# A change to a kernel

A Trainium2 kernel in raw Bass. Each change is traced through the code before it is run; then its result is given, and at the end why.

## The inputs

From the reference program:

~~~python
kernel_name = 'mk_macaron_d1_jaxref_r8_b4f904'
~~~

The reference program's inputs, by name, type and shape:

~~~text
L0_attn_u: float32 [8, 512, 128]
L0_attn_WA: float32 [128, 128]
L0_attn_WB: float32 [128, 128]
L0_attn_WAf: float32 [128, 128]
L0_attn_WBf: float32 [128, 128]
L0_attn_w1: float32 [1, 128]
L0_attn_w2: float32 [1, 128]
L0_attn_b: float32 [1]
L0_attn_Wc: float32 [1, 128]
L0_ffn_centroids: float32 [64, 128]
L0_ffn_expert_biases: float32 [64]
L0_ffn_Ws_up: float32 [128, 64]
L0_ffn_Ws_down: float32 [64, 128]
L0_ffn_W_up: float32 [64, 128, 64]
L0_ffn_W_down: float32 [64, 64, 128]
~~~

## The kernel

This version passes the check below. Parts that the changes do not touch are left out, as marked.

~~~python
from contextlib import ExitStack
import concourse.bass as bass
from concourse import mybir
B, T, D = 8, 512, 128
E, F, TOPK = 64, 64, 8
P = 128
NB = T // P
R = P // E
NJ = F // R
NT = NJ + 1
RING = 5
SLOTS = -(-NT // RING) * RING
# ... lines 13 to 16 left out
AW = D + 2
# ... lines 18 to 23 left out
LN_EPS = 1e-5
SUM_EPS = 2 * 1e-8
WARM_START, WARM_ROWS = 11, 1
TAKEN = -3.0e38
class Phase:
# ... lines 29 to 39 stand in the diff
    "stat0": (7, 8), "aggr0": 8, "rstd0": 9, "shift0": 10, "norm0_act": 11,
    "v": 11, "v_copy": 14, "wu_hi": (None, None, None, 4, 8, 12, 16, 20),
    "wu_lo": (None, None, None, 7, 11, 15, 19, 23), "wd_hi": (None, 3, 6, 10, 14, 18, 22, 24),
    "wd_lo": (None, 5, 9, 13, 17, 21, 25, 27),
    "late": 2, "late_act": 1,
}
AT_SECOND = {
    "x_t": 27, "x_copy": 27, "x_split": 28, "aff": 29, "sig": 30, "bias": 29, "max": 30, "take": 30,
    "gate": 30, "sum": 30, "inv": 34,
    "y_t": 5, "x1": 6, "stat1": (7, 7), "aggr1": 8, "rstd1": 8, "norm1": (9, 10), "xu": 11, "u_t": 14,
# ... lines 50 to 79 stand in the diff
    "x_t": 27, "x_copy": 27, "x_split": 28, "aff": 29, "sig": 30, "bias": 29, "max": 30, "take": 30,
    "gate": 30, "sum": 30, "inv": 34,
    "y_t": 5, "x1": 6, "stat1": (7, 7), "aggr1": 8, "rstd1": 8, "norm1": (9, 10), "xu": 11, "u_t": 14,
    "u_copy": 14, "attn": 17, "tanh": 18, "gamma": 16, "x2": (19, 19),
    "stat2": (20, 21), "aggr2": 21, "rstd2": 22, "norm2": (23, 23),
    "y": 2,
}
AT_LAST = {
    "y_t": 4,
    "out": 4, "keep": 11, "late": 2,
}
def over_phases(eng, phase):
    phase(Phase(0, 0, AT_FIRST, prep=(0, 0, 1), norm0=1, first=True))
    phase(Phase(1, 1, AT_SECOND, mid=0, norm2=0, prep=(1, 2, 0), keep=0, norm0=2))
    phase(Phase(2, 0, AT_THIRD, prep=(1, 0, 2), mid=1))
    with eng.Fori(2, B - 1) as c:
        phase(Phase(2 * c - 1, 1, AT_STEADY_A, norm2=c - 1, post=c - 2, prep=(c, 2, c - 1), keep=c - 1, norm0=c + 1, use=c - 1))
        phase(Phase(2 * c, 0, AT_STEADY_B, prep=(c, 0, c + 1), mid=c, use=c))
    c = B - 1
    at = {k: v for k, v in AT_STEADY_A.items() if k not in NORM0}
# ... lines 100 to 102 left out
def build(nc, x, route_dram, shared_dram, mix_dram, w_up, w_down, out):
# ... lines 104 to 106 left out
    with ctx:
        def sb(name, shape, dt=fp32, align=32):
            return ctx.enter_context(nc.sbuf_tensor(name, shape, dt, align_bytes=align))
        def sem(name):
            return ctx.enter_context(nc.semaphore(name))
        ROW, TILE = 512 * 4, P * 4
# ... lines 113 to 118 left out
        x_raw = sb("x_raw", [P, T], fp32, ROW)
        cw = [sb(f"cw{q}", [P, T], fp32, ROW) for q in range(2)]
        gated = sb("gated", [P, ORING, T], fp32, ROW)
        sh_low = sb("sh_low", [F, T], fp32, ROW)
        x_in, x_res = sb("x_in", [P, NB, D], fp32, ROW), sb("x_res", [P, NB, D], fp32, ROW)
        x1, x2, x2_kept = (sb(n, [P, NB, D], fp32, ROW) for n in ("x1", "x2", "x2_kept"))
        out_sb = sb("out_sb", [P, NB, D], fp32, ROW)
        normed = [sb(f"normed{k}", [P, NB, D], fp32, ROW) for k in range(3)]
        xu = sb("xu", [P, NB, D], fp32, ROW)
        y_sb = sb("y_sb", [P, T], fp32, ROW)
        SU, SD, SW = 0, P, 2 * P
# ... lines 130 to 135 left out
        e0, e1 = sb("e0", [P, P], fp32, TILE), sb("e1", [P, P], fp32, TILE)
        zeros_r = sb("zeros_r", [P, P], fp32r, TILE)
        mix = sb("mix", [P, BC + 2], fp32, TILE)
        u_mid = sb("u_mid", [P, T + 2], fp32, TILE)
        ident, ce_raw, bias_b = route[:, 0:P], route[:, P:P + E], route[:, P + E:P + 2 * E]
        wb_sb, wbf_sb, b_col = mix[:, 0:P], mix[:, P:2 * P], mix[:, BC:BC + 1]
        b_half = sb("b_half", [P, 1])
        neg_half = sb("neg_half", [P, NB])
        neg_mean, half_rstd = sb("neg_mean", [P, NB]), sb("half_rstd", [P, NB])
        stats = [sb(f"stats{k}", [P, NB, 6]) for k in range(3)]
        mv = [sb(f"mv{k}", [P, NB, 2]) for k in range(3)]
        var_eps = [sb(f"var_eps{k}", [P, NB]) for k in range(3)]
        rstd = [sb(f"rstd{k}", [P, NB]) for k in range(3)]
        th, gamma = sb("th", [P, NB]), sb("gamma", [P, NB])
        sig, biased, taken = sb("sig", [P, NB, E]), sb("biased", [P, NB, E]), sb("taken", [P, NB, E])
        top = sb("top", [P, NB, TOPK])
        w_sel, w_dup = sb("w_sel", [P, NB, E + 1]), sb("w_dup", [P, NB, E, R], fp32, TILE)
# ... lines 153 to 159 stand in the diff
        side = ctx.enter_context(nc.psum_tensor("side", [P, 2 * T], fp32))
        side0, side1 = side[:, 0:T], side[:, T:2 * T]
        att = side[:, :].rearrange("p (n c) -> p n c", c=AS)
        aff = side1.rearrange("p (n d) -> p n d", n=NB)[:, :, 0:E]
        side_rows = [s.rearrange("p (n d) -> p n d", n=NB) for s in (side0, side1)]
        route_in, shared_in, mix_in = sem("route_in"), sem("shared_in"), sem("mix_in")
        wu_in, wd_in = [sem(f"wu_in{i}") for i in range(NPIECE)], [sem(f"wd_in{i}") for i in range(NPIECE)]
        consts_set, v_done, sm_hi_done, sm_lo_done = (sem(s) for s in ("consts_set", "v_done", "sm_hi_done", "sm_lo_done"))
        su_done, sh_moved, sh_added = sem("su_done"), sem("sh_moved"), sem("sh_added")
        half_normed, half_turned = sem("half_normed"), sem("half_turned")
        zeros_set, neg_mean_done, half_copied, half_rstd_done = (sem(n) for n in ("zeros_set", "neg_mean_done", "half_copied", "half_rstd_done"))
        first_scaled, first_cw_half, first_hi_done = sem("first_scaled"), sem("first_cw_half"), sem("first_hi_done")
        v_copied, half_b_done = sem("v_copied"), sem("half_b_done")
        wu_hi_done, wd_hi_done = sem("wu_hi_done"), sem("wd_hi_done")
        wd_lo_done = [sem("wd_lo_done_vector"), sem("wd_lo_done_pool")]
        wu_lo_done = sem("wu_lo_done")
        up_done, silu_done, gate_done, hi_done = (sem(s) for s in ("up_done", "silu_done", "gate_done", "hi_done"))
        lo_done = [sem("lo_done_vector"), sem("lo_done_pool")]
        down_done, y_copied, y_turned = sem("down_done"), sem("y_copied"), sem("y_turned")
        x_in_done, x_res_done, out_stored = sem("x_in_done"), sem("x_res_done"), sem("out_stored")
        stat_done, mv_done = [sem(f"stat_done{k}") for k in range(3)], [sem(f"mv_done{k}") for k in range(3)]
        eps_done, rstd_done = [sem(f"eps_done{k}") for k in range(3)], [sem(f"rstd_done{k}") for k in range(3)]
        norm_done = [sem(f"norm_done{k}") for k in range(3)]
        def pair(name):
            return [sem(f"{name}{q}") for q in range(2)]
        x_turned, x_copied, x_hi_done, x_lo_done = pair("x_turned"), pair("x_copied"), pair("x_hi_done"), pair("x_lo_done")
        aff_done, half_tanh_done = pair("aff_done"), pair("half_tanh_done")
        sig_done, bias_done, top_done, taken_done = pair("sig_done"), pair("bias_done"), pair("top_done"), pair("taken_done")
        sel_done, sum_done, inv_done = pair("sel_done"), pair("sum_done"), pair("inv_done")
        first_dup_done = sem("first_dup_done")
        dup_done, cw_turned, cw_done = pair("dup_done"), pair("cw_turned"), pair("cw_done")
# ... lines 191 to 197 stand in the diff
        def before(t):
            return (0, t) if t >= 0 else (1, t + SLOTS)
        def low_count(ph, t):
            back, t = before(t)
            return NLOW[t % 2] * (ph.p - back) + t // 2 + 1
        def halves(ph, name, t):
            at = ph.at.get(name, ())
# ... lines 205 to 207 left out
            return slice(h * n // 2, (h + 1) * n // 2)
        def hold(eng, s, value):
            eng.wait_ge(s, value)
            if not isinstance(value, int):
# ... lines 212 to 219 stand in the diff
        @block.sync
        def _(sp):
            def rows_of(dram, c):
                return dram[bass.ds(c, 1), :, :].rearrange("o (n p) d -> p (o n) d", p=P)
            def load_x(c, wait=True):
                if wait:
                    sp.wait_ge(norm_done[0], c)
                sp.dma_start(x_in[:, :, :], rows_of(x, c)).then_inc(x_in_done, 16)
            def load_res(c, wait=True):
                if wait:
                    sp.wait_ge(x1_done, c)
                sp.dma_start(x_res[:, :, :], rows_of(x, c)).then_inc(x_res_done, 16)
            def store(c):
                sp.wait_ge(out_done, c + 1)
                sp.dma_start(rows_of(out, c), out_sb[:, :, :]).then_inc(out_stored, 16)
            def load_pieces(i):
# ... lines 236 to 245 stand in the diff
            load_pieces(0)
            load_pieces(1)
            load_x(1)
            sp.dma_start(mix[:, :], mix_dram).then_inc(mix_in, 16)
            load_pieces(2)
            load_pieces(3)
# ... lines 252 to 265 stand in the diff
            turn_weights(2 * B - 3)
            store(B - 2)
            for h in range(2):
                sp.wait_ge(out_done, B + h)
                sp.dma_start(rows_of(out, B - 1)[:, half(h, NB), :], out_sb[:, half(h, NB), :]).then_inc(out_stored, 16)
            sp.wait_ge(out_stored, 16 * (B + 1))
        @block.gpsimd
        def _(pool):
            def rstd_of(k, c):
                hold(pool, mv_done[k], c + 1)
# ... lines 276 to 278 left out
            def x_split(q, n):
                hold(pool, x_copied[q], n + 1)
                nc.gpsimd.tensor_copy(x_hi[q][:, :], x_raw[:, :]).then_inc(x_hi_done[q], 1)
                pool.wait_ge(x_hi_done[q], n + 1)
                nc.gpsimd.tensor_tensor(x_lo[q][:, :], x_raw[:, :], x_hi[q][:, :].bitcast(fp32),
                                        ALU.subtract).then_inc(x_lo_done[q], 1)
            def low_part(ph, t):
                i = t % GRING
# ... lines 287 to 300 stand in the diff
                    pool.wait_ge(first_hi_done, 1)
                else:
                    pool.wait_ge(wu_hi_done, i)
                nc.gpsimd.tensor_tensor(wu_lo[:, js, :], wu_raw[:, js, :], wu_hi[:, js, :].bitcast(fp32),
# ... lines 305 to 314 left out
            def phase(ph):
                for t in range(SLOTS):
                    if (t - 1) % 2 and 0 < t <= NT:
                        low_part(ph, t - 1)
                    if ph.at.get("mix") == t:
                        mix_weights()
                    if t in ph.at.get("wu_lo", ()):
                        split_up(ph.at["wu_lo"].index(t))
                    if t in ph.at.get("wd_lo", ())[VW:]:
                        split_down(ph.at["wd_lo"].index(t))
                    for k, c in ((0, ph.norm0), (1, ph.mid), (2, ph.mid)):
                        if ph.at.get(f"rstd{k}") == t:
# ... lines 327 to 332 stand in the diff
                    if ph.at.get("gamma") == t:
                        hold(pool, tanh_done, ph.mid + 1)
                        nc.gpsimd.tensor_scalar(gamma[:, :], th[:, :], 0.5, 0.5, ALU.mult, ALU.add).then_inc(gamma_done, 1)
                    if ph.at.get("keep") == t:
                        if ph.post is not None:
                            pool.wait_ge(out_done, ph.post + 1)
                        hold(pool, x2_done, ph.keep + 1)
                        nc.gpsimd.tensor_copy(x2_kept[:, :, :], x2[:, :, :]).then_inc(kept_done, 1)
                    if ph.at.get("x_split") == t:
                        x_split(1 - ph.q, ph.prep[0])
# ... lines 343 to 352 left out
            split_up(1)
            pool.wait_ge(first_dup_done, 2)
            split_up(2)
            over_phases(pool, phase)
# ... lines 357 to 363 stand in the diff
                nc.scalar.activation(sig[:, :, :], aff, ACT.Tanh, scale=0.5).then_inc(half_tanh_done[q], 1)
                act.wait_ge(half_tanh_done[q], n + 1)
                nc.scalar.activation(sig[:, :, :], sig[:, :, :], ACT.Copy, bias=1.0).then_inc(sig_done[q], 1)
# ... lines 367 to 375 stand in the diff
                nc.scalar.activation(up[i][:, :], up[i][:, :], ACT.Silu).then_inc(silu_done, 1)
            def move_shared(ph):
                act.wait_ge(up_done, NT * ph.p + 1)
                act.wait_ge(sh_added, ph.p - 1)
                nc.scalar.copy(sh_low[:, :], up[0][F:P, :]).then_inc(sh_moved, 1)
# ... lines 381 to 383 left out
            def high_shared(ph):
                act.wait_ge(silu_done, NT * ph.p + 2)
                nc.scalar.copy(g_hi[0:F, 0, :], up[0][0:F, :]).then_inc(hi_done, 1)
            def up_steps(ph, t):
                if ph.first:
                    silu(ph, t)
                    if t == 1:
                        act.wait_ge(silu_done, 1)
                        nc.scalar.copy(g_hi[:, 0, :], up[0][:, :]).then_inc(hi_done, 1)
# ... lines 393 to 399 left out
            def high_part(ph, t):
                act.wait_ge(gate_done, NJ * ph.p + t)
                src = gated[:, t // 2 % ORING, :] if t % 2 else up[t % RING][:, :]
                nc.scalar.copy(g_hi[:, t % GRING, :], src).then_inc(hi_done, 1)
            def shared_weights():
                nc.scalar.copy(su_both[:, 0:F], sm_hi[:, SU:SU + F].bitcast(fp32)).then_inc(su_done, 1)
# ... lines 406 to 415 stand in the diff
                nc.scalar.copy(e0[:, 0:1], side1[:, 0:1])
                nc.scalar.copy(e1[:, P - 1:P], side1[:, T - 1:T]).then_inc(u_copied, 1)
            def phase(ph):
                if ph.late is not None:
                    for t in range(ph.late_act + 1):
                        up_steps(ph, t)
                    if ph.first:
                        act.wait_ge(first_cw_half, 1)
                        nc.scalar.copy(cw[0][:, half(0, T)], side0[:, half(0, T)])
                        act.wait_ge(cw_turned[0], 1)
                        nc.scalar.copy(cw[0][:, half(1, T)], side1[:, half(1, T)]).then_inc(cw_done[0], 1)
                    else:
                        cw_copy(ph.q, ph.use)
                    if not ph.first:
                        y_copy(ph.p)
                for t in range(SLOTS):
                    if t < NT and (ph.late is None or t > ph.late_act):
# ... lines 433 to 436 left out
                        act.wait_ge(consts_set, 1)
                        shared_weights()
                    if t in ph.at.get("wu_hi", ()):
                        split_up(ph.at["wu_hi"].index(t))
# ... lines 441 to 456 stand in the diff
                        act.wait_ge(x_in_done, 16 * (ph.norm0 + 1))
                        act.wait_ge(shift_done, 1)
                        for m in range(NB):
                            made = nc.scalar.activation(normed[0][:, m, :], x_in[:, m, :], ACT.Identity,
                                                        bias=shift[:, m:m + 1], scale=rstd[0][:, m:m + 1])
                        made.then_inc(norm_done[0], 1)
                    if ph.at.get("tanh") == t:
                        act.wait_ge(att_done, ph.mid + 1)
                        nc.scalar.activation(th[:, :].unsqueeze(2), att[:, :, D:D + 1], ACT.Tanh, bias=b_half[:, :],
                                             scale=0.5).then_inc(tanh_done, 1)
            def split_up(i):
                js = slice(i * JS, (i + 1) * JS)
                act.wait_ge(wu_in[i * NPIECE // NSPLIT], 16)
                nc.scalar.copy(wu_hi[:, js, :], wu_raw[:, js, :]).then_inc(wu_hi_done, 1)
            def split_down(i):
                js = slice(i * JS, (i + 1) * JS)
                act.wait_ge(wd_in[i * NPIECE // NSPLIT], 16)
                nc.scalar.copy(wd_hi[:, js, :], wd_raw[:, js, :]).then_inc(wd_hi_done, 1)
# ... lines 475 to 477 left out
            for m in range(NB):
                made = nc.scalar.activation(normed[0][:, m, :], x_in[:, m, :], ACT.Identity, bias=neg_mean[:, m:m + 1])
                if m == NB // 2 - 1:
                    made.then_inc(half_normed, 1)
            made.then_inc(norm_done[0], 1)
            act.wait_ge(shared_in, 16)
            nc.scalar.copy(sm_hi[:, :], sm_raw[:, :]).then_inc(sm_hi_done, 1)
            act.wait_ge(norm_done[0], 1)
            act.wait_ge(rstd_done[0], 1)
            for m in range(NB):
                made = nc.scalar.activation(normed[1][:, m, :], normed[0][:, m, :], ACT.Copy, scale=rstd[0][:, m:m + 1])
            made.then_inc(first_scaled, 1)
            split_up(1)
            act.wait_ge(x_turned[0], 1)
            nc.scalar.copy(x_hi[0][:, :], up[RING - 1][:, :]).then_inc(x_hi_done[0], 1)
            act.wait_ge(bias_done[0], 1)
            act.wait_ge(half_rstd_done, 1)
            for m in range(NB):
                made = nc.scalar.activation(sig[:, m, :], aff[:, m, :], ACT.Tanh, scale=half_rstd[:, m:m + 1])
            made.then_inc(half_tanh_done[0], 1)
            act.wait_ge(half_tanh_done[0], 1)
            nc.scalar.activation(sig[:, :, :], sig[:, :, :], ACT.Copy, bias=1.0).then_inc(sig_done[0], 1)
# ... lines 500 to 502 left out
            for h in range(2):
                act.wait_ge(down_done, 2 * B * NT)
                act.wait_ge(y_turned, 2 * B - 1)
                nc.scalar.copy(y_sb[:, half(h, T)], y_ps[:, half(h, T)]).then_inc(y_copied, 1)
        @block.vector
        def _(dve):
            def stat(k, c, blocks=range(NB), last=True):
# ... lines 510 to 513 left out
                for n in blocks:
                    made = nc.vector.bn_stats(stats[k][:, n, :], norm_from[k][:, n, :])
                if last:
                    made.then_inc(stat_done[k], 1)
            def aggr(k, c):
                hold(dve, stat_done[k], c + 1)
                for n in range(NB):
                    last = nc.vector.bn_aggr(mv[k][:, n, :], stats[k][:, n, :])
                last.then_inc(mv_done[k], 1)
            def norm(k, c, blocks=range(NB), last=True, part=None):
                dve.wait_ge(rstd_done[k], c + 1)
                for n in blocks:
                    made = nc.vector.tensor_scalar(normed[k][:, n, :], norm_from[k][:, n, :], mv[k][:, n, 0:1],
                                                   rstd[k][:, n:n + 1], ALU.subtract, ALU.mult)
                if last:
                    made.then_inc(norm_done[k], 1)
                elif part is not None:
                    made.then_inc(part, 1)
# ... lines 532 to 535 left out
            def find_top(q, n):
                hold(dve, bias_done[q], n + 1)
                for m in range(NB):
                    last = nc.vector.max(top[:, m, :], biased[:, m, :])
                last.then_inc(top_done[q], 1)
            def take_top(q, n):
                hold(dve, top_done[q], n + 1)
                for m in range(NB):
                    last = nc.vector.match_replace(taken[:, m, :], top[:, m, :], biased[:, m, :], TAKEN)
                last.then_inc(taken_done[q], 1)
            def select(q, n):
                dve.wait_ge(sig_done[q], n + 1)
# ... lines 548 to 556 left out
            def spread(q, n, by_dma):
                dve.wait_ge(inv_done[q], n + 1)
                if by_dma:
                    nc.vector.tensor_tensor(w_norm[:, :, :], w_sel[:, :, 0:E], w_inv[:, :].unsqueeze(2).to_broadcast([P, NB, E]),
                                            ALU.mult).then_inc(dup_done[q], 1)
                    return
                nc.vector.tensor_tensor(*spread_operands, ALU.mult).then_inc(dup_done[q], 1)
            def gate(ph, t):
                i = t % RING
                dve.wait_ge(silu_done, NT * ph.p + t + (ph.first or t > 1))
                nc.vector.tensor_tensor(gated[:, t // 2 % ORING, :] if t % 2 else up[i][:, :], up[i][:, :], cw[ph.q][:, :],
# ... lines 568 to 578 left out
            def add_shared(ph):
                dve.wait_ge(sh_moved, ph.p)
                nc.vector.tensor_tensor(up[0][0:F, :], up[0][0:F, :], sh_low[:, :], ALU.add).then_inc(sh_added, 1)
            def split_low(lo, raw, hi, i, made, done):
                js = slice(i * JS, (i + 1) * JS)
# ... lines 584 to 593 stand in the diff
                n = ph.prep[0] if ph.prep else None
                for t in range(SLOTS):
                    if t == 0 and not ph.first:
                        add_shared(ph)
                    if t == 1:
                        if ph.late is not None:
                            low_part(ph, 0)
                        dve.wait_ge(cw_done[ph.q], ph.use + 1)
                    if t == 2 and ph.late is None:
                        low_part(ph, 0)
                    if 0 < t < NT:
                        gate(ph, t)
                    if t % 2 and 1 < t <= NT:
                        low_part(ph, t - 1)
                    if t in ph.at.get("wd_lo", ())[:VW]:
                        split_low(wd_lo, wd_raw, wd_hi, ph.at["wd_lo"].index(t), wd_hi_done, wd_lo_done[0])
                    if ph.at.get("v_copy") == t:
# ... lines 611 to 615 left out
                    for k, c in ((0, ph.norm0), (1, ph.mid), (2, ph.mid)):
                        blocks, last = halves(ph, f"stat{k}", t)
                        if blocks:
                            stat(k, c, blocks, last)
                        if ph.at.get(f"aggr{k}") == t:
                            aggr(k, c)
                        blocks, last = halves(ph, f"norm{k}", t)
                        if blocks:
                            norm(k, c, blocks, last)
                    if ph.at.get("shift0") == t:
                        dve.wait_ge(rstd_done[0], ph.norm0 + 1)
                        nc.vector.scalar_tensor_tensor(shift[:, :], mv[0][:, :, 0], -1.0, rstd[0][:, :],
                                                       ALU.mult, ALU.mult).then_inc(shift_done, 1)
                    for name, step in (("bias", add_bias), ("max", find_top), ("take", take_top), ("gate", select), ("sum", sum_up), ("inv", invert)):
                        if ph.at.get(name) == t:
                            step(q, n)
                    if ph.at.get("inv") == t:
                        spread(q, n, ph.cw_dma)
# ... lines 634 to 640 stand in the diff
                        dve.wait_ge(gamma_done, ph.mid + 1)
                        dve.wait_ge(xu_done, ph.mid + 1)
                        dve.wait_ge(kept_done, ph.mid)
                        for m in blocks:
                            made = nc.vector.scalar_tensor_tensor(x2[:, m, :], att[:, m, 0:D], gamma[:, m:m + 1], xu[:, m, :],
                                                                  ALU.mult, ALU.add)
# ... lines 647 to 653 stand in the diff
            nc.vector.memset(u_mid[:, T:T + 2], 0.0)
            for edge in (e0, e1):
                nc.vector.memset(edge[:, :], 0.0)
            nc.vector.memset(w_sel[:, :, E:E + 1], SUM_EPS)
# ... lines 658 to 662 left out
            for h in range(2):
                dve.wait_ge(half_turned, h + 1)
                nc.vector.tensor_copy(x_raw[:, half(h, T)], up[2 + h][:, half(h, T)]).then_inc((half_copied, x_copied[0])[h], 1)
            dve.wait_ge(rstd_done[0], 1)
            dve.wait_ge(aff_done[0], 1)
            for m in range(NB):
                made = nc.vector.scalar_tensor_tensor(biased[:, m, :], aff[:, m, :], rstd[0][:, m:m + 1], bias_b[:, :],
                                                      ALU.mult, ALU.add)
            made.then_inc(bias_done[0], 1)
# ... lines 672 to 674 left out
            nc.vector.tensor_tensor(x_lo[0][:, :], up[RING - 1][:, :], x_hi[0][:, :].bitcast(fp32), ALU.subtract).then_inc(x_lo_done[0], 1)
# ... lines 676 to 683 left out
            dve.wait_ge(out_stored, 16 * (B - 1))
            dve.wait_ge(kept_done, B)
            for h in range(2):
                dve.wait_ge(y_turned, 2 * B + h)
                nc.vector.scalar_tensor_tensor(out_sb[:, half(h, NB), :], side_rows[h][:, half(h, NB), :], 0.5,
                                               x2_kept[:, half(h, NB), :], ALU.mult, ALU.add).then_inc(out_done, 1)
        @block.tensor
        def _(pe):
# ... lines 692 to 700 left out
            def turn(dst, src):
                for n in range(NB):
                    last = nc.tensor.transpose(rows(dst, n), src(n), ident[:, :])
                return last
            def turn_x(q, n, k, c):
                pe.wait_ge(norm_done[k], c + 1)
                turn(side1, lambda m: normed[k][:, m, :]).then_inc(x_turned[q], 1)
            def affinity_blocks(blocks):
                for m in blocks:
                    last = nc.tensor.matmul(aff[:, m, :], rows(x_raw, m), ce_raw[:, :], start=True, stop=True)
                return last
            def affinities(q, n):
                pe.wait_ge(x_copied[q], n + 1)
                affinity_blocks(range(NB)).then_inc(aff_done[q], 1)
            def turn_cw(q, n, first=False):
                def block(m):
                    return w_dup[:, m, :, :].rearrange("p e r -> p (e r)")
                if first:
                    for h in range(2):
                        pe.wait_ge(first_dup_done, h + 1)
                        for m in range(h * NB // 2, (h + 1) * NB // 2):
                            last = nc.tensor.transpose(rows((side0, side1)[h], m), block(m), ident[:, :])
                        last.then_inc((first_cw_half, cw_turned[0])[h], 1)
                else:
                    pe.wait_ge(dup_done[q], n + 1 - (q == 0))
                    turn(side0, block).then_inc(cw_turned[q], 1)
            def turn_y(p):
                pe.wait_ge(y_copied, p)
                turn(side0, lambda m: rows(y_sb, m)).then_inc(y_turned, 1)
            def attention(c):
                pe.wait_ge(u_copied, c + 1)
                pe.wait_ge(mix_done, 1)
                for m in range(NB):
# ... lines 734 to 736 left out
                    last = nc.tensor.matmul(o, u_mid[:, a + 1:a + 1 + P], mix[:, A2:A2 + AW], start=False, stop=not edge)
                    if m == 0:
                        last = nc.tensor.matmul(o, e0[:, :], mix[:, I1:I1 + AW], start=False, stop=True)
                    if m == NB - 1:
                        last = nc.tensor.matmul(o, e1[:, :], mix[:, I2:I2 + AW], start=False, stop=True)
                last.then_inc(att_done, 1)
            def up_product(ph, t):
                q, o = ph.q, up[t % RING]
                if ph.first and t == 0:
# ... lines 746 to 748 left out
                    pe.wait_ge(x_lo_done[q], 1)
# ... lines 750 to 757 left out
            def down_product(ph, t):
                made, t = low_count(ph, t), before(t)[1]
                pe.wait_ge(lo_done[t % 2], made)
                i = t % GRING
                if t > 0:
                    last = split_product(y_ps[:, :], (wd_hi[:, t - 1, :], wd_lo[:, t - 1, :]), (g_hi[:, i, :], g_lo[:, i, :]),
                                         False, t == NT - 1)
                else:
                    nc.tensor.matmul(y_ps[:, :], sm_hi[:, SD:SD + D], g_hi[:, i, :], start=True, stop=False)
                    last = nc.tensor.matmul(y_ps[:, :], sm_lo[:, SD:SD + D], g_hi[:, i, :], start=False, stop=False)
                last.then_inc(down_done, 1)
# ... lines 769 to 774 left out
            def phase(ph):
                q = 1 - ph.q
                for t in range(SLOTS):
# ... lines 778 to 780 left out
                    if before(t - LAG)[1] < NT and not (ph.first and t < LAG):
                        if t == LAG:
                            pe.wait_ge(y_copied, ph.p)
# ... lines 784 to 789 left out
                    if t == 0:
                        if ph.first:
                            pe.wait_ge(x_hi_done[0], 1)
                        else:
                            pe.wait_ge(x_lo_done[ph.q], ph.use + 1)
# ... lines 795 to 798 left out
                    if ph.late == t:
                        turn_cw(ph.q, ph.use, ph.first)
                    if ph.at.get("v") == t:
                        pe.wait_ge(mix_in, 16)
                        pe.wait_ge(cw_done[0], 1)
                        nc.tensor.matmul(side0[:, 256:258], wb_sb[:, :], mix[:, I1 + D:I1 + AW], start=True, stop=True)
                        nc.tensor.matmul(side0[:, 258:260], wbf_sb[:, :], mix[:, I2 + D:I2 + AW], start=True, stop=True).then_inc(v_done, 1)
                    if ph.at.get("x_t") == t:
                        turn_x(q, *ph.prep)
# ... lines 808 to 817 stand in the diff
                            pe.wait_ge(v_copied, 2)
                        turn_cw(q, ph.prep[0])
                    if ph.at.get("u_t") == t:
                        if ph.steady_b:
                            pe.wait_ge(sig_done[q], ph.prep[0] + 1)
# ... lines 823 to 828 stand in the diff
            pe.wait_ge(consts_set, 1)
            pe.wait_ge(route_in, 16)
            for h in range(2):
                if h == 0:
                    pe.wait_ge(half_normed, 1)
                else:
                    pe.wait_ge(norm_done[0], 1)
                for m in range(h * NB // 2, (h + 1) * NB // 2):
                    last = nc.tensor.transpose(rows(up[2 + h], m), normed[0][:, m, :], ident[:, :])
                last.then_inc(half_turned, 1)
            pe.wait_ge(half_copied, 1)
            affinity_blocks(range(0, NB // 2))
            pe.wait_ge(x_copied[0], 1)
            affinity_blocks(range(NB // 2, NB)).then_inc(aff_done[0], 1)
            pe.wait_ge(first_scaled, 1)
            turn(up[RING - 1], lambda m: normed[1][:, m, :]).then_inc(x_turned[0], 1)
# ... lines 845 to 848 left out
            pe.wait_ge(out_done, B - 1)
            for h in range(2):
                pe.wait_ge(y_copied, 2 * B + h)
                for m in range(h * NB // 2, (h + 1) * NB // 2):
                    last = nc.tensor.transpose(rows((side0, side1)[h], m), rows(y_sb, m), ident[:, :])
                last.then_inc(y_turned, 1)
# ... lines 855 to 881 left out
~~~

## The check

Each version is built for the chip and then run in the instruction-level simulator with its race detector on. The run must end, and the outputs must be finite and agree with the reference within bounds. A version can fail by a data race, a semaphore race, a deadlock, NaN or inf, wrong values, a read of memory that it has not written, or a refusal by the build. The simulator fills memory that was never written with NaN and refuses most reads of bytes that still belong to an earlier tile.

## Change 1, to the kernel above

~~~diff
--- before.py
+++ after.py
@@ -29,11 +29,12 @@
     def __init__(self, p, q, at, prep=None, norm0=None, mid=None, norm2=None, keep=None, post=None, first=False, use=None):
         self.p, self.q, self.at, self.first, self.late = p, q, at, first, at.get("late")
         self.late_act = at.get("late_act", self.late)
-        self.cw_dma = prep is not None and "cw_pack" in at
+        self.cw_dma, self.x_dma = "cw_pack" in at, prep is not None and "x_t" not in at
+        self.y_dma, self.u_dma = "y_join" in at, "u_join" in at
         self.use = p // 2 if isinstance(p, int) else use
         self.steady_a, self.steady_b = prep is not None and post is not None, prep is not None and mid is not None and norm2 is None
         self.prep, self.norm0, self.mid, self.norm2, self.keep, self.post = prep, norm0, mid, norm2, keep, post
-NORM0 = ("stat0", "aggr0", "rstd0", "norm0")
+NORM0 = ("stat0", "aggr0", "rstd0", "norm0", "x_pack", "x_join")
 AT_FIRST = {
     "x_t": 15, "x_copy": 15, "x_split": 29, "aff": 18, "sig": 21, "bias": 19, "max": 21, "take": 21,
     "gate": 21, "sum": 21, "inv": 28, "cw_t": 33, "cw_copy": 33,
@@ -50,30 +51,29 @@
     "u_copy": 14, "attn": 17, "tanh": 18, "gamma": 16, "x2": (19, 19),
     "stat2": (20, 21), "aggr2": 21, "rstd2": 22, "norm2": (23, 23),
     "y": 2, "mix": 2,
-    "stat0": (11, 12), "aggr0": 13, "rstd0": 13, "norm0": (15, 16),
-    "keep": 26,
+    "stat0": (11, 12), "aggr0": 13, "rstd0": 13, "norm0": (15, 16), "x_pack": (23, 25),
+    "keep": 27,
 }
 AT_THIRD = {
-    "x_t": 4, "x_copy": 4, "x_split": 5, "aff": 7, "sig": 9, "bias": 8, "max": 9, "take": 9,
-    "gate": 9, "sum": 9, "inv": 15, "cw_pack": (15, 17), "cw_copy": 23,
+    "x_join": (1, 3), "x_split": 5, "aff": 7, "sig": 9, "bias": 8, "max": 9, "take": 9,
+    "gate": 9, "sum": 9, "inv": 15, "cw_pack": (17, 21), "cw_join": (25, 27),
     "y_t": 6, "x1": 8, "stat1": (10, 12), "aggr1": 13, "rstd1": 14, "norm1": (16, 18), "xu": 19, "u_t": 22,
     "u_copy": 22, "attn": 25, "tanh": 25, "gamma": 25, "x2": (27, 28),
-    "stat2": (29, 30), "aggr2": 30, "rstd2": 31, "norm2": (33, 34),
+    "stat2": (29, 30), "aggr2": 30, "rstd2": 31, "norm2": (33, 34), "x2_pack": (33, 34),
     "late": 3,
 }
 AT_STEADY_A = {
-    "x_t": 6, "x_copy": 6, "x_split": 9, "aff": 10, "sig": 13, "bias": 11, "max": 13, "take": 13,
-    "gate": 13, "sum": 13, "inv": 21, "cw_pack": (21, 23), "cw_copy": 29,
-    "y_t": 6,
-    "stat0": (20, 22), "aggr0": 24, "rstd0": 25, "norm0": (28, 30),
-    "y": 2, "out": 8, "keep": 11,
+    "x2_join": (1, 3), "x_split": 15, "aff": 9, "sig": 13, "bias": 11, "max": 13, "take": 13,
+    "gate": 13, "sum": 13, "inv": 21, "cw_pack": (21, 23), "cw_join": (29, 31),
+    "y_join": (5, 7), "out": 10, "keep": 13, "y": 2,
+    "stat0": (16, 17), "aggr0": 18, "rstd0": 19, "norm0": (22, 24), "x_pack": (25, 27), "x_join": (33, 34),
 }
 AT_STEADY_B = {
-    "x_t": 1, "x_copy": 1, "x_split": 3, "aff": 6, "sig": 8, "bias": 7, "max": 8, "take": 8,
-    "gate": 8, "sum": 8, "inv": 15, "cw_pack": (15, 17), "cw_copy": 23,
-    "y_t": 6, "x1": 8, "stat1": (10, 12), "aggr1": 13, "rstd1": 14, "norm1": (16, 18), "xu": 19, "u_t": 22,
-    "u_copy": 22, "attn": 25, "tanh": 25, "gamma": 25, "x2": (27, 28),
-    "stat2": (29, 30), "aggr2": 30, "rstd2": 31, "norm2": (33, 34),
+    "x_split": 9, "aff": 5, "sig": 8, "bias": 7, "max": 11, "take": 11,
+    "gate": 12, "sum": 12, "inv": 15, "cw_pack": (25, 26), "cw_join": (29, 30),
+    "y_join": (5, 7), "x1": 7, "stat1": (8, 9), "aggr1": 10, "rstd1": 10, "norm1": (13, 14), "xu": 23, "u_pack": (15, 17), "u_join": (19, 21),
+    "attn": 25, "tanh": 25, "gamma": 25, "x2": (27, 28),
+    "stat2": (29, 30), "aggr2": 30, "rstd2": 31, "norm2": (33, 34), "x2_pack": (33, 34),
     "y": 2,
 }
 AT_MID_PREP = {
@@ -153,7 +153,11 @@
         w_sum, w_inv = sb("w_sum", [P, NB]), sb("w_inv", [P, NB])
         u16 = mybir.dt.uint16
         w_norm = sb("w_norm", [P, NB, E])
-        w_halves, cw_halves = sb("w_halves", [P, NB, 2, P], u16, TILE), sb("cw_halves", [P, NB, 2, P], u16, TILE)
+        w_halves = w_dup[:, :, :, :].rearrange("p n e r -> p (n e r)").bitcast(u16).rearrange("p (h n c) -> p h n c", h=2, n=NB)
+        y_halves = y_sb[:, :].bitcast(u16).rearrange("p (h t) -> p h t", h=2)
+        n_halves = sb("n_halves", [P, 2, NB, P], u16, TILE)
+        cw_turned_halves, n_turned_halves = (sb(n, [P, 2, NB, P], u16, TILE) for n in ("cw_turned_halves", "n_turned_halves"))
+        y_turned_halves = sb("y_turned_halves", [P, 2, NB, P], u16, TILE)
         shift = sb("shift", [P, NB])
         up = [ctx.enter_context(nc.psum_tensor(f"up{i}", [P, T], fp32)) for i in range(RING)]
         y_ps = ctx.enter_context(nc.psum_tensor("y_ps", [P, T], fp32))
@@ -191,7 +195,7 @@
         x1_done, xu_done, u_turned, u_copied = (sem(s) for s in ("x1_done", "xu_done", "u_turned", "u_copied"))
         att_done, tanh_done, gamma_done, mix_done = (sem(s) for s in ("att_done", "tanh_done", "gamma_done", "mix_done"))
         x2_done, kept_done, out_done = sem("x2_done"), sem("kept_done"), sem("out_done")
-        w_packed, cw_moved = sem("w_packed"), sem("cw_moved")
+        w_packed, cw_moved, x_packed, x_moved, x2_packed, x2_moved, u_packed, u_moved, y_moved = (sem(n) for n in ("w_packed", "cw_moved", "x_packed", "x_moved", "x2_packed", "x2_moved", "u_packed", "u_moved", "y_moved"))
         held, power_set, shift_done = sem("held"), sem("power_set"), sem("shift_done")
         norm_from = [x_in, x1, x2]
         norm_from_done = [None, x1_done, x2_done]
@@ -212,8 +216,12 @@
                 eng.sem_inc(held, 1)
         def rows(ap, n):
             return ap[:, n * P:(n + 1) * P]
-        def halves_of(ap, n):
-            return ap.bitcast(u16).rearrange("p (n c h) -> p n h c", n=n, h=2)
+        def words(ap, h):
+            return ap.bitcast(u16).rearrange("p (c h) -> p c h", h=2)[:, :, h]
+        def blocks_of(ap, h):
+            return ap.bitcast(u16).rearrange("p n (d h) -> p n d h", h=2)[:, :, :, h]
+        def plane(halves, h):
+            return halves[:, h, :, :].rearrange("p n c -> p (n c)")
         spread_operands = (w_dup[:, :, :, :], w_sel[:, :, 0:E].unsqueeze(3).to_broadcast([P, NB, E, R]),
                            w_inv[:, :].unsqueeze(2).unsqueeze(3).to_broadcast([P, NB, E, R]))
         block = ctx.enter_context(nc.Block())
@@ -236,10 +244,24 @@
                 js = slice(i * JP, (i + 1) * JP)
                 sp.dma_start(wu_raw[:, js, :], w_up[:, js, :]).then_inc(wu_in[i], 16)
                 sp.dma_start(wd_raw[:, js, :], w_down[:, js, :]).then_inc(wd_in[i], 16)
+            def turn(halves, turned, done):
+                rows_in = halves.rearrange("p h n c -> p (h n c)") if len(halves.shape) == 4 else halves.rearrange("p h t -> p (h t)")
+                sp.dma_start(turned[:, :, :, :].rearrange("p h n c -> p (h n) c"), rows_in, transpose=True).then_inc(done, 16)
             def turn_weights(p):
                 hold(sp, w_packed, p - 1)
-                sp.dma_start(cw_halves[:, :, :, :].rearrange("p n h c -> p (n h) c"), w_halves[:, :, :, :].rearrange("p n h c -> p (n h c)"),
-                             transpose=True).then_inc(cw_moved, 16)
+                turn(w_halves, cw_turned_halves, cw_moved)
+            def turn_x(c):
+                hold(sp, x_packed, c - 1)
+                turn(n_halves[:, :, :, :], n_turned_halves, x_moved)
+            def turn_x2(c):
+                hold(sp, x2_packed, c)
+                turn(n_halves[:, :, :, :], n_turned_halves, x2_moved)
+            def turn_u(c):
+                hold(sp, u_packed, c - 1)
+                turn(n_halves[:, :, :, :], n_turned_halves, u_moved)
+            def turn_y(p):
+                hold(sp, y_copied, p)
+                turn(y_halves, y_turned_halves, y_moved)
             load_x(0, wait=False)
             sp.dma_start(route[:, :], route_dram).then_inc(route_in, 16)
             sp.dma_start(sm_raw[:, :], shared_dram).then_inc(shared_in, 16)
@@ -252,14 +274,22 @@
             load_res(0, wait=False)
             load_x(2)
             load_res(1)
+            turn_x(2)
             turn_weights(2)
             with sp.Fori(2, B - 1) as c:
+                turn_x2(c - 1)
+                turn_y(2 * c - 1)
                 load_x(c + 1)
                 store(c - 2)
                 sp.wait_ge(out_stored, 16 * (c - 1))
                 load_res(c)
                 turn_weights(2 * c - 1)
+                turn_x(c + 1)
+                turn_y(2 * c)
+                turn_u(c)
                 turn_weights(2 * c)
+            turn_x2(B - 2)
+            turn_y(2 * B - 3)
             store(B - 3)
             sp.wait_ge(out_stored, 16 * (B - 2))
             load_res(B - 1)
@@ -287,14 +317,47 @@
                 pool.wait_ge(hi_done, NT * ph.p + t + 1)
                 nc.gpsimd.tensor_tensor(g_lo[:, i, :], gated[:, t // 2 % ORING, :], g_hi[:, i, :].bitcast(fp32),
                                         ALU.subtract).then_inc(lo_done[1], 1)
+            def pack(halves, h, made, words_of, value, done):
+                if h == 0:
+                    hold(pool, made, value)
+                last = nc.gpsimd.tensor_copy(halves[:, h, :, :], words_of)
+                if h == 1:
+                    last.then_inc(done, 1)
             def pack_weights(ph, h):
                 n = ph.prep[0]
-                hold(pool, dup_done[1 - ph.q], n + 1 - (ph.q == 1))
-                halves = w_norm[:, :, :].bitcast(u16).rearrange("p n (e h) -> p n e h", h=2)[:, :, :, h]
-                made = nc.gpsimd.tensor_copy(w_halves[:, :, h, :].rearrange("p n (e r) -> p n e r", r=R),
-                                             halves.unsqueeze(3).to_broadcast([P, NB, E, R]))
+                if h == 0:
+                    hold(pool, dup_done[1 - ph.q], n + 1 - (ph.q == 1))
+                made = nc.gpsimd.tensor_copy(w_halves[:, h, :, :].rearrange("p n (e r) -> p n e r", r=R),
+                                             blocks_of(w_norm[:, :, :], h).unsqueeze(3).to_broadcast([P, NB, E, R]))
                 if h == 1:
                     made.then_inc(w_packed, 1)
+            def join_weights(ph, h):
+                q = 1 - ph.q
+                if h == 0:
+                    hold(pool, cw_moved, 16 * (ph.p - 1))
+                made = nc.gpsimd.tensor_copy(words(cw[q][:, :], h), plane(cw_turned_halves, h))
+                if h == 1:
+                    made.then_inc(cw_done[q], 1)
+            def join_x(q, h, moved, value):
+                if h == 0:
+                    hold(pool, moved, value)
+                made = nc.gpsimd.tensor_copy(words(x_raw[:, :], h), plane(n_turned_halves, h))
+                if h == 1:
+                    made.then_inc(x_copied[q], 1)
+            def join_u(c, h):
+                if h == 0:
+                    hold(pool, u_moved, 16 * (c - 1))
+                made = nc.gpsimd.tensor_copy(words(u_mid[:, 1:T], h), plane(n_turned_halves, h)[:, 1:T])
+                if h == 1:
+                    nc.gpsimd.tensor_copy(e0[:, 0:1].bitcast(u16), n_turned_halves[:, :, 0, 0])
+                    nc.gpsimd.tensor_copy(e1[:, P - 1:P].bitcast(u16), n_turned_halves[:, :, NB - 1, P - 1]).then_inc(u_copied, 1)
+            def join_y(ph, h):
+                dst = out_sb if ph.post is not None else x1
+                if h == 0:
+                    hold(pool, y_moved, 16 * (ph.p - 2))
+                made = nc.gpsimd.tensor_copy(blocks_of(dst[:, :, :], h), y_turned_halves[:, h, :, :])
+                if h == 1:
+                    made.then_inc(y_turned, 1)
             def split_up(i):
                 js = slice(i * JS, (i + 1) * JS)
                 if i == 0:
@@ -327,6 +390,26 @@
                             rstd_of(k, c)
                     if t in ph.at.get("cw_pack", ()):
                         pack_weights(ph, ph.at["cw_pack"].index(t))
+                    if t in ph.at.get("cw_join", ()):
+                        join_weights(ph, ph.at["cw_join"].index(t))
+                    if t in ph.at.get("x_pack", ()):
+                        h = ph.at["x_pack"].index(t)
+                        pack(n_halves, h, norm_done[0], blocks_of(normed[0][:, :, :], h), ph.norm0 + 1, x_packed)
+                    if t in ph.at.get("x_join", ()):
+                        c = ph.norm0 if ph.norm0 is not None else ph.prep[2]
+                        join_x(1, ph.at["x_join"].index(t), x_moved, 16 * (c - 1))
+                    if t in ph.at.get("x2_join", ()):
+                        join_x(0, ph.at["x2_join"].index(t), x2_moved, 16 * ph.prep[2])
+                    if t in ph.at.get("x2_pack", ()):
+                        h = ph.at["x2_pack"].index(t)
+                        pack(n_halves, h, norm_done[2], blocks_of(normed[2][:, :, :], h), ph.mid + 1, x2_packed)
+                    if t in ph.at.get("u_pack", ()):
+                        h = ph.at["u_pack"].index(t)
+                        pack(n_halves, h, norm_done[1], blocks_of(normed[1][:, :, :], h), ph.mid + 1, u_packed)
+                    if t in ph.at.get("u_join", ()):
+                        join_u(ph.mid, ph.at["u_join"].index(t))
+                    if t in ph.at.get("y_join", ()):
+                        join_y(ph, ph.at["y_join"].index(t))
                     if ph.at.get("xu") == t:
                         pool.wait_ge(norm_done[1], ph.mid + 1)
                         nc.gpsimd.tensor_tensor(xu[:, :, :], x1[:, :, :], normed[1][:, :, :], ALU.add).then_inc(xu_done, 1)
@@ -357,7 +440,7 @@
         @block.scalar
         def _(act):
             def x_copy(q, n):
-                act.wait_ge(x_turned[q], n + 1)
+                act.wait_ge(x_turned[q], 1 + (n > 0))
                 nc.scalar.copy(x_raw[:, :], side1).then_inc(x_copied[q], 1)
             def sigmoid(q, n):
                 act.wait_ge(bias_done[q], n + 1)
@@ -367,9 +450,6 @@
             def cw_copy(q, n):
                 act.wait_ge(cw_turned[q], 1 + (n > 0))
                 nc.scalar.copy(cw[q][:, :], side0).then_inc(cw_done[q], 1)
-            def cw_join(ph):
-                act.wait_ge(cw_moved, 16 * (ph.p - 1))
-                nc.scalar.copy(halves_of(cw[1 - ph.q][:, :], NB), cw_halves[:, :, :, :]).then_inc(cw_done[1 - ph.q], 1)
             def silu(ph, t):
                 i = t % RING
                 act.wait_ge(up_done, NT * ph.p + t + 1)
@@ -406,10 +486,14 @@
                 nc.scalar.copy(su_high[:, 0:F], sm_hi[:, SU:SU + F].bitcast(fp32)).then_inc(su_done, 1)
                 act.wait_ge(sm_lo_done, 1)
                 nc.scalar.copy(su_both[:, F:P], sm_lo[:, SU:SU + F].bitcast(fp32)).then_inc(su_done, 1)
-            def y_copy(p):
+            def y_copy(p, by_dma=False):
                 act.wait_ge(down_done, NT * p)
                 act.wait_ge(y_turned, p - 1)
-                nc.scalar.copy(y_sb[:, :], y_ps[:, :]).then_inc(y_copied, 1)
+                if by_dma:
+                    planes = y_ps[:, :].bitcast(u16).rearrange("p (t h) -> p h t", h=2)
+                    nc.scalar.copy(y_halves, planes).then_inc(y_copied, 1)
+                else:
+                    nc.scalar.copy(y_sb[:, :], y_ps[:, :]).then_inc(y_copied, 1)
             def u_copy(c):
                 act.wait_ge(u_turned, c + 1)
                 nc.scalar.copy(u_mid[:, 1:T], side1[:, 1:T])
@@ -441,16 +525,13 @@
                     if t in ph.at.get("wd_hi", ()):
                         split_down(ph.at["wd_hi"].index(t))
                     if ph.at.get("y") == t:
-                        y_copy(ph.p)
+                        y_copy(ph.p, ph.y_dma)
                     if ph.at.get("x_copy") == t:
                         x_copy(1 - ph.q, ph.prep[0])
                     if ph.at.get("sig") == t:
                         sigmoid(1 - ph.q, ph.prep[0])
                     if ph.at.get("cw_copy") == t:
-                        if ph.cw_dma:
-                            cw_join(ph)
-                        else:
-                            cw_copy(1 - ph.q, ph.prep[0])
+                        cw_copy(1 - ph.q, ph.prep[0])
                     if ph.at.get("u_copy") == t:
                         u_copy(ph.mid)
                     if ph.at.get("norm0_act") == t:
@@ -584,10 +665,10 @@
                 dve.wait_ge(made, i + 1)
                 nc.vector.tensor_tensor(lo[:, js, :], raw[:, js, :], hi[:, js, :].bitcast(fp32),
                                         ALU.subtract).then_inc(done, 1)
-            def last_sum(p, c):
+            def last_sum(p, c, y_rows):
                 dve.wait_ge(y_turned, p)
                 dve.wait_ge(kept_done, c + 1)
-                nc.vector.scalar_tensor_tensor(out_sb[:, :, :], side_rows[0], 0.5, x2_kept[:, :, :],
+                nc.vector.scalar_tensor_tensor(out_sb[:, :, :], y_rows, 0.5, x2_kept[:, :, :],
                                                ALU.mult, ALU.add).then_inc(out_done, 1)
             def phase(ph):
                 q = 1 - ph.q
@@ -634,7 +715,7 @@
                     if ph.at.get("x1") == t:
                         dve.wait_ge(y_turned, ph.p)
                         dve.wait_ge(x_res_done, 16 * (ph.mid + 1))
-                        nc.vector.scalar_tensor_tensor(x1[:, :, :], side_rows[0], 0.5, x_res[:, :, :],
+                        nc.vector.scalar_tensor_tensor(x1[:, :, :], x1[:, :, :] if ph.y_dma else side_rows[0], 0.5, x_res[:, :, :],
                                                        ALU.mult, ALU.add).then_inc(x1_done, 1)
                     blocks, last = halves(ph, "x2", t)
                     if blocks:
@@ -647,7 +728,7 @@
                         if last:
                             made.then_inc(x2_done, 1)
                     if ph.at.get("out") == t:
-                        last_sum(ph.p, ph.post)
+                        last_sum(ph.p, ph.post, out_sb[:, :, :] if ph.y_dma else side_rows[0])
             nc.vector.memset(g_hi[:, 0, :].bitcast(fp32), 0.0)
             nc.vector.memset(zeros_r[:, :].bitcast(fp32), 0.0).then_inc(zeros_set, 1)
             nc.vector.memset(u_mid[:, 0:1], 0.0)
@@ -808,10 +889,7 @@
                     if ph.at.get("aff") == t:
                         affinities(q, ph.prep[0])
                     if ph.at.get("y_t") == t:
-                        if ph.steady_a:
-                            pe.wait_ge(x2_done, ph.norm2 + 1)
-                        else:
-                            pe.wait_ge(cw_done[ph.q], ph.use + 1)
+                        pe.wait_ge(cw_done[ph.q], ph.use + 1)
                         turn_y(ph.p)
                     if ph.at.get("cw_t") == t:
                         if ph.first:
@@ -823,6 +901,8 @@
                         pe.wait_ge(norm_done[1], ph.mid + 1)
                         turn(side1, lambda m: normed[1][:, m, :]).then_inc(u_turned, 1)
                     if ph.at.get("attn") == t:
+                        if ph.u_dma:
+                            pe.wait_ge(sig_done[q], ph.prep[0] + 1)
                         attention(ph.mid)
             pe.wait_ge(zeros_set, 1)
             keep_busy(WARM_START, y_ps[:, :], zeros_r[:, :], g_hi[:, 0, :])
~~~

### Trace

1. Hunks in diff order.
- Phase: `cw_dma`, `x_dma`, `y_dma`, `u_dma` are set; `NORM0` gains `x_pack`, `x_join`.
- Schedules: SECOND gains `x_pack`; THIRD and STEADY_A/B trade `x_t`/`x_copy`/`cw_copy` for pack and join slots, STEADY_A also `y_t`, and STEADY_B also `y_t`/`u_t`/`u_copy`. `AT_MID_PREP` is unchanged.
- Buffers: `w_halves` becomes a view of `w_dup`, `y_halves` of `y_sb`; new `n_halves` and three turned buffers, u16 [P,2,4,128].
- Semaphores: `x_packed`, `x_moved`, `x2_*`, `u_*`, `y_moved`.
- SP: `turn_x`, `turn_x2`, `turn_u`, `turn_y`, with new places in its stream.
- Pool: pack and join functions; joins increment `cw_done`, `x_copied`, `u_copied`, `y_turned`.
- ACT: `x_copy` waits `1 + (n > 0)`; `cw_join` removed; `y_copy` gains a u16 form.
- DVE: `last_sum` and x1 take SBUF rows.
- PE: the `x2_done` wait before `turn_y` is dropped; a `sig_done` wait is added before attention.

2. Shapes and legality. `turn` feeds 1024 u16 columns and writes [P,8,128]; block j of the output holds the transpose of columns 128j onward, so `plane(n_turned_halves, h)` is `(n c)`, matching `words(x_raw, h)` at 512 elements. `y_turned_halves[:, h]` is [P,4,128], as is `blocks_of(dst, h)`. `w_dup` is 512 fp32, hence 1024 u16, hence (2,4,128). `y_copy` reads u16 from PSUM on ACT; the Trainium skill's PSUM page allows VectorE and ScalarE to read any dtype at element alignment. The pool joins touch SBUF only, and the transposes are issued from SP (an HWDGE queue) in one stream. Net growth is 4 KiB per partition; the total cannot be formed, as several allocations are left out.

3. Is `n_halves` overwritten while a transpose still reads it? In A, `join_x(0, ...)` waits `x2_moved` at slot 1 before `x_pack` at 25. `join_x(1, ...)` waits `x_moved` at A slot 33 before `u_pack` at B 15. `join_u` waits `u_moved` at 19 before `x2_pack` at 33. Each refill follows a full-count wait on the same engine. `n_turned_halves` is read by each join before the pack whose increment releases the next transpose.

4. Counts for x, with B = 8. `x_packed`: SECOND makes 1, A at c=2 makes 2; `turn_x(2)` holds 1, `turn_x(3)` holds 2. THIRD's join waits 16*(2-1)=16; A at c=2 waits 16*(3-1)=32, the second transpose. `x2_moved`: c=2 waits 16; phase 13 waits 96, met by five loop transposes plus `turn_x2(B - 2)`. `x_copied[1]`: FIRST 1, THIRD 2, A for c=2..6 reaches 7, `AT_MID_PREP`'s `x_copy` makes 8.

5. Counts for y. `join_y` waits `16 * (ph.p - 2)`: phase 3 wants 16, after `turn_y(3)`; phase 13 wants 176, eleven transposes, being ten in the loop and `turn_y(2 * B - 3)`. `y_turned` is raised by PE in phases 1 and 2 and by the pool in 3 to 13, so `y_copy`'s `p - 1` keeps step.

6. Does THIRD's `x_join` overwrite `x_raw` while SECOND's affinities at slot 29 read it? `x_moved` alone does not order that, since `x_pack` was at 23 and 25. The pool's `low_part` for tile 31 waits `hi_done` 65; that high part waits `gate_done`, and DVE's gate 31 follows its bias step at slot 29, which consumes the affinities. ACT's sigmoid at slot 30 waits `bias_done` as well. The order holds.

7. The dropped `x2_done` wait. A's affinities write `side1` after `x_copied[0]`, whose chain is `x2_moved`, `x2_packed`, `norm_done[2]`, hence after x2 read `att`. B's attention waits `sig_done`, covering the last read of `aff`. `out_sb` in `join_y`: SP waits `out_stored` before `load_res(c)`; DVE's x1 waits `x_res_done`, and the pool then waits `norm_done[1]`, all before the next A. These close.

8. SP order for trip c=2: `turn_x2(1)`, `turn_y(3)`, `load_x(3)`, `store(0)`, `load_res(2)`, `turn_weights(3)`, `turn_x(3)`, `turn_y(4)`, `turn_u(2)`, `turn_weights(4)`. The pool reaches x2_join 1, y_join 5, cw_pack 21, x_pack 25, then in B y_join 5, u_pack 15, cw_pack 25. The orders agree, so no cycle forms here.

9. The u path. Who still raises `u_turned`? Only the PE line `turn(side1, lambda m: normed[1][:, m, :]).then_inc(u_turned, 1)`, under `if ph.at.get("u_t") == t`. Before the change SECOND, THIRD, every STEADY_B and `AT_MID_PREP` carried `"u_t"`, giving 1+1+5+1 = 8. Now STEADY_B carries `"u_pack": (15, 17), "u_join": (19, 21)` and no `u_t`; `join_u` increments `u_copied` only. The producers left are phases 1 and 2 plus `AT_MID_PREP`: three increments.

10. Who waits on it? `def u_copy(c): act.wait_ge(u_turned, c + 1)` is context in the diff, unaltered, whereas `x_copy` was rebased to `1 + (n > 0)`. SECOND calls it with mid 0 (wants 1) and THIRD with mid 1 (wants 2); both are met. The five B phases do not call it. `AT_MID_PREP` still has `"u_t": 14, ... "u_copy": 14`. The constructor line for that phase is left out. It is the one that must finish chunk 7's x1 and attention, since the loop's B stops at `mid` = 6, and its other waits use `ph.mid + 1`; so `mid` is B - 1 = 7. ACT then waits `u_turned >= 8`, and the value ends at 3.

11. Can anything lift it? No new line increments `u_turned`, and PE's own turn in that phase gives only the third count. `u_copied` stands at 7 (two ACT copies, five pool joins), and PE's `attention(7)` wants 8. So ACT stops at slot 14 of phase 14, PE stops at slot 17, DVE waits for `silu_done`, and SP for `out_done`. No schedule avoids it.

12. Remaining places. `cw_turned[1]` at `AT_LAST` wants 2 and gets FIRST plus its own. `cw_moved` wants 16*(p-1): THIRD 16, phase 3 32, matching `turn_weights(2)` and `(3)`. `w_dup` is repacked in THIRD after `dup_done[1]`, behind DVE's `cw_done[0]` wait that follows PE's read of it.

13. Weighing: shapes, buffer reuse and the other counts hold, and no unordered access was found. The `u_turned` shortfall is certain given mid 7, and is met in the second-to-last phase. The forecast is a hang with ACT waiting for 8 on a semaphore that reaches 3.

Verdict before the run: it deadlocks (chance of passing: 4 in 100).

### Result

The version failed with a data race.

~~~text
RaceCondition: Single-core race (core 0)
WRITE(x_raw) without proper synchronization with prior op READ(x_raw) which is Pool instruction #72, but this WRITE is only synchronized with Pool instructions through #71.
Prior Instruction I-290 :  PL TensorTensor wait:S[x_hi_done0]>=2 out=[dt.float32r@x_lo0_set:[[512, 128], [1, 512]]] in=[dt.float32@x_raw_set:[[512, 128], [1, 512]], dt.float32@x_hi0_set:[[512, 128], [1, 512]]] op=AluOpType.subtract  update:S[x_lo_done0]++1
Current Instruction I-296 :  PL TensorCopy wait:S[x_moved]>=16 out=[dt.uint16@x_raw_set:[[1024, 128], [2, 512]]] in=[dt.uint16@n_turned_halves_set:[[1024, 128], [1, 512]]] 
~~~

## Trying a fix

Pool TensorCopy I-296, which waits `x_moved` >= 16, is THIRD's `join_x(1, 0, ...)`. It overwrites `x_raw` while Pool's subtraction I-290 (#72), SECOND's `x_split(0, 1)` at slot 28, may still read it. `x_moved` reports a transpose of data packed at slots 23 and 25, before that split; the split's own `x_hi_done` wait reaches only #71. The change moved this write from ACT, behind PE's wait on `x_lo_done`, to Pool. The join needs the subtraction's completion: `x_lo_done[0]` is 2 in THIRD and c + 1 in steady A, which equals the branch's local `c`. The later `x_join` and `x2_join` packs follow their splits. Steps 9 to 11 name another slip: `u_copy` wants 8 where likely only three PE turns count, so it is rebased too.

~~~diff
--- before.py
+++ after.py
@@ -398,4 +398,6 @@
                     if t in ph.at.get("x_join", ()):
                         c = ph.norm0 if ph.norm0 is not None else ph.prep[2]
+                        if ph.at["x_join"].index(t) == 0:
+                            pool.wait_ge(x_lo_done[0], c)
                         join_x(1, ph.at["x_join"].index(t), x_moved, 16 * (c - 1))
                     if t in ph.at.get("x2_join", ()):
@@ -496,5 +498,5 @@
                     nc.scalar.copy(y_sb[:, :], y_ps[:, :]).then_inc(y_copied, 1)
             def u_copy(c):
-                act.wait_ge(u_turned, c + 1)
+                act.wait_ge(u_turned, min(c, 2) + 1)
                 nc.scalar.copy(u_mid[:, 1:T], side1[:, 1:T])
                 nc.scalar.copy(e0[:, 0:1], side1[:, 0:1])
~~~

The join now starts only after the subtraction's own increment, and that increment precedes the wait in Pool's stream, so no cycle forms. The count is 2 in THIRD and 3 to 7 in the loop. `u_copy` is called only with Python integers and asks for 1, 2 and 3, matching the three remaining turns. The risk is a further race among the many moved buffers, or a left-out line that departs from the likely phase arguments. Chance of passing: 57 in 100.

The patched version passed the check.

The run confirms that the two edits together pass; the patched version was not run on a chip. The new wait cures the race as checked. In THIRD it is needed; at A's `x_join` it likely adds no order, since the pack at slots 25 and 27 follows the split at 15. The `u_turned` edit rests on a left-out line for `mid` and no run tested it alone. All of the change is kept.

## Why change 1 failed

The deciding rule is the checker's, from the message: pool program order does not count. Before the change, PE's wait on `x_lo_done` stood in front of ACT's write. The Trainium skill's GPSIMD page places the hazard between different Q7 cores. Here both operands start at partition 0 over 128 partitions, so each core rewrites only what it read itself. By that page only the checker objects to this pair, so on a chip the new wait likely changes no result; no version was run on one.

The trace in hindsight. Step 6 fell short. Its chain for the affinities stands, but it asked only whether `x_join` overwrites `x_raw` "while SECOND's affinities at slot 29 read it" and ended "The order holds". The pool's own reads of `x_raw` in the split at slot 28 were never listed, so "no unordered access was found" in step 13 missed one.

Steps 9 to 11 likely found a second fault: `u_turned` ends at 3 against a wait for 8, if the left-out constructor gives `mid` 7. The patched version has that wait rebased to 3, and no run showed the hang or tested the edit alone. The race lies in phase 2, long before phase 14, so the forecast of a deadlock failed because the earlier fault was missed.

To carry over. When a buffer's writer moves to another engine, list every reader of the old contents, the new engine's own included, and find for each, in the new writer's chain, a wait on its completion or, for a compute reader, on that of a later compute instruction of the same engine or an explicit drain of that engine. For the checker, Pool program order is no such wait.
